# A change to a kernel

A Trainium2 kernel in raw Bass. Each change is traced through the code before it is run; then its result is given, and at the end why.

## The inputs

From the reference program:

~~~python
kernel_name = 'mk_gnn_resnorm_d2_gnn_r32_a20d9f'
~~~

The reference program's inputs, by name, type and shape:

~~~text
x: float32 [50000, 96]
src: int32 [50000]
dst: int32 [50000]
edge_attr_96: float32 [50000, 96]
edge_weight: float32 [50000]
L0_gnn_W_edge: float32 [96, 96]
L0_gnn_b_edge: float32 [96]
L0_gnn_eps: float32 []
L0_gnn_W1: float32 [96, 96]
L0_gnn_b1: float32 [96]
L0_gnn_W2: float32 [96, 96]
L0_gnn_b2: float32 [96]
~~~

## The kernel

This version passes the check below. Parts that the changes do not touch are left out, as marked.

~~~python
import concourse.bass as bass
from concourse import mybir
from contextlib import ExitStack
def gnn_kernel(nc, x, src, dst, edge_attr, edge_weight, w_edge_t, b_edge, eps, w1_t, b1, w2_t, b2, out):
    fp32 = mybir.dt.float32
    i32 = mybir.dt.int32
    ALU = mybir.AluOpType
    ACT = mybir.ActivationFunctionType
    ENG = mybir.EngineType
    N, D = x.shape
    assert N == src.shape[0]
    P = 128
    G = 5
    BLK = G * P
    NB = N // BLK
    TAIL = N - NB * BLK
    NT = NB * G + 1
    PAIRS = NB // 2
    assert NB % 2 == 0 and 0 < TAIL <= P and NB < P
    WIDTHS = (2, 3, 4)
    WIDE = WIDTHS[-1]
    ROWS = (NB + 1) * BLK
    SPARE = BLK
    DIV, SHIFT = -(-1024 // G), 10
    assert all(t * DIV >> SHIFT == t // G for t in range(NT))
    ENTRY = 8
    SPAN, FIT = G, G + 1
    LEAD = 2
    REACH = G * (LEAD + 1) - WIDE
    LN_EPS = 1e-5
    BANK = 512
    def short(i, s):
        return isinstance(i, int) and 2 * i + s == NB
    def by_block(a, i, s):
        if short(i, s):
            return a[NB * BLK:N, :]
        return a[0:NB * BLK, :].rearrange("(b p g) d -> b p (g d)", p=P, g=G)[2 * i + s, :, :]
    def by_tile(a, i, s):
        if short(i, s):
            return a[NB * BLK:N, :].rearrange("(g p) d -> p g d", g=1)
        return a[0:NB * BLK, :].rearrange("(b g p) d -> b p g d", p=P, g=G)[2 * i + s, :, :, :]
    def table_block(t, i, s):
        return t[0:ROWS, :].rearrange("(b p g) d -> b p (g d)", p=P, g=G)[2 * i + s, :, :]
    def as_row(a, i, s):
        if short(i, s):
            return a.rearrange("(o n) -> o n", o=1)[:, NB * BLK:N].to_broadcast([TAIL, TAIL])
        r = a[0:NB * BLK].rearrange("(b o n) -> b o n", o=1, n=BLK)[2 * i + s, :, :]
        return r.to_broadcast([P, BLK])
    col = lambda a: a.rearrange("(n o) -> n o", o=1)
    src_c, dst_c, w_c = col(src), col(dst), col(edge_weight)
    table = [nc.dram_tensor(f"table{k}", [ROWS + SPARE, D], fp32, kind="Internal").ap() for k in range(2)]
    local_dram = nc.dram_tensor("local_dram", [N], fp32, kind="Internal").ap()
    h_dram = nc.dram_tensor("h_dram", [N, D], fp32, kind="Internal").ap()
    plan_dram = nc.dram_tensor("plan_dram", [NB + 1, ENTRY], i32, kind="Internal").ap()
    ctx = ExitStack()
    with ctx:
        def sb(name, shape, dt=fp32):
            return ctx.enter_context(nc.sbuf_tensor(name, shape, dt))
        def pb(name, shape):
            return ctx.enter_context(nc.psum_tensor(name, shape, fp32))
        def sem(name):
            return ctx.enter_context(nc.semaphore(name))
        ident = sb("ident", [P, P])
        after = sb("after", [P, BLK], mybir.dt.bfloat16)
# ... lines 65 to 72 left out
        eps1 = sb("eps1", [P, 1])
# ... lines 74 to 81 left out
        WORK = 9632
# ... lines 83 to 99 left out
            def __init__(self, tensor, at=0):
                self.tensor, self.at = tensor, at
            def take_one(self, width, dt):
                self.at += width
                return self.tensor[:, self.at - width:self.at].bitcast(dt)
            def take(self, width, dt=fp32):
                a = self.tensor[:, self.at:self.at + 2 * width]
                self.at += 2 * width
                if dt is not fp32:
                    a = a.bitcast(dt)
                return a.rearrange("p (s w) -> p s w", s=2)
# ... lines 111 to 113 left out
        def places(groups):
            found = {}
            for a, z in groups:
                for k in range(a, z):
                    for g in range(k, z):
                        found[k, g] = len(found) * P
            return found
        HOT = WORK - G * WIDE * P
        hot = [work[:, HOT + g * WIDE * P:HOT + (g + 1) * WIDE * P] for g in range(G)]
        hot1 = [count_up] + hot[1:]
        F = Buffers()
        F.groups = [(0, 3), (3, G)]
        F.tri = places(F.groups)
        a = Area(work)
        F.attr, F.got, F.pre, F.msg = (a.take(G * D) for _ in range(4))
        assert a.at <= HOT
        a = Area(work)
        F.xin, F.hin = a.take(G * D), a.take_one(G * D, fp32).unsqueeze(1).to_broadcast([P, 2, G * D])
        F.key_row, F.local_row = [a.take_one(BLK, i32)] * 2, a.take(BLK)
        F.same, F.msg1, F.sums = a.take(len(F.tri) * P), a.take(G * D), a.take(G * D)
        assert a.at <= HOT + WIDE * P
        a = Area(work)
        F.ain, F.bin, F.ab, F.res = (a.take(G * D) for _ in range(4))
        a = Area(nodes)
        M = Buffers()
        M.groups = [(0, G)]
        M.tri = places(M.groups)
        M.attr, M.got, M.pre, M.msg, M.sums = (a.take(G * D) for _ in range(5))
        M.msg1 = M.msg
        M.key_row, M.same = [a.take_one(BLK, i32), a.take_one(BLK, i32)], a.take(len(M.tri) * P)
        M.xin, M.ain, M.hin, M.y, M.res, M.fin = (a.take(G * D) for _ in range(6))
        assert a.at <= NT * D
        count_i = hot[0].bitcast(i32)
# ... lines 147 to 164 left out
        F.out_ps, F.sum_ps = [tot_ps[1]] * 2, [tot_ps[0]] * 2
        M.out_ps, M.sum_ps = mid, tot_ps
        F.back, M.back = 1, 2
        s_pool_go = sem("s_pool_go")
        s_sp_go = sem("s_sp_go")
# ... lines 170 to 172 left out
        s_iota = sem("s_iota")
        s_number = sem("s_number")
        s_eps = sem("s_eps")
        s_zero = sem("s_zero")
# ... lines 177 to 211 left out
        class Node:
            def __init__(self, tag):
                two = lambda name: [sem(f"{tag}_{name}{s}") for s in range(2)]
                self.x_in, self.stored = two("x_in"), two("stored")
                self.h = sem(f"{tag}_h")
                self.tp = sem(f"{tag}_tp")
                self.ts = sem(f"{tag}_ts")
                self.hid_mm = sem(f"{tag}_hid_mm")
                self.hid = sem(f"{tag}_hid")
                self.out_mm = sem(f"{tag}_out_mm")
                self.ab = sem(f"{tag}_ab")
                self.y = sem(f"{tag}_y")
                self.stats = sem(f"{tag}_stats")
                self.mv = sem(f"{tag}_mv")
                self.std = sem(f"{tag}_std")
                self.rstd = sem(f"{tag}_rstd")
                self.res = sem(f"{tag}_res")
                self.kept = two("kept")
                self.shift = sem(f"{tag}_shift")
        e0, e1 = Edge("e0"), Edge("e1")
        n0, n1 = Node("n0"), Node("n1")
        def had(i, s, back):
            return not isinstance(i, int) or 2 * i + s >= back
        def size(i, s):
            return (1, TAIL) if short(i, s) else (G, P)
        def steps(eng, *stages):
            lead = max(ahead for ahead, _ in stages)
            behind = max(0, -min(ahead for ahead, _ in stages))
            def step(i, s):
                for ahead, stage in stages:
                    o = s + ahead
                    if not isinstance(i, int) or 0 <= 2 * i + o <= NB:
                        stage(i + o // 2, o % 2)
            start = 1 + (behind + 1) // 2
            end = (NB - 2 - lead) // 2 + 1
            for n in range(-lead, 2 * start):
                step(n // 2, n % 2)
            with eng.Fori(start, end) as i:
                step(i, 0)
                step(i, 1)
            for n in range(2 * end, NB + 1 + behind):
                step(n // 2, n % 2)
        def put_before(eng, e, m, i, s):
            for q, (a, z) in enumerate(m.groups):
                eng.wait_ge(e.put_done[s][q], 16 * (z - a) * i)
        def put_all(eng, e, m):
            for s in range(2):
                for q, (a, z) in enumerate(m.groups):
                    eng.wait_ge(e.put_done[s][q], 16 * (z - a) * PAIRS + (16 if s == q == 0 else 0))
        def gathered(i, s):
            return 16 * G * i + 16 if short(i, s) else 16 * G * (i + 1)
        def entry_of(i, s, a, b):
            at = (2 * i + s) * ENTRY
            return plan[:, bass.ds(at + a, b - a)] if not isinstance(i, int) else plan[:, at + a:at + b]
        def edge_cols(a, i, s):
            at, n = (2 * i + s) * G, size(i, s)[0]
            return a[:, bass.ds(at, n)] if not isinstance(i, int) else a[:, at:at + n]
        def by_span(eng, span, by_width, widths=WIDTHS):
            if len(widths) == 1:
                by_width(widths[0])
                return
            with eng.If(span < widths[0]):
                by_width(widths[0])
            with eng.Else():
                by_span(eng, span, by_width, widths[1:])
        def own(i, s):
            at, width = (2 * i + s) * G * D, size(i, s)[0] * D
            return nodes[:, bass.ds(at, width)] if not isinstance(i, int) else nodes[:, at:at + width]
        def y_of(m, i, s):
            return own(i, s) if m is F else m.y[:, s, :]
        def window(first, w):
            return nodes[:, bass.ds(first * D, w * D)]
        CLEARS = 2 * (NB + 2)
        AHEAD = LEAD + 2
        block = ctx.enter_context(nc.Block())
        @block.sync
        def _(sp):
            reps = BLK // TAIL
            assert reps * TAIL == BLK
            for rows_1d, to, done in ((dst, tile_dst, s_dst), (src, tile_src, s_rows), (edge_weight, tile_w, s_rows)):
                sp.dma_start(to[0:NB, :], rows_1d[0:NB * BLK].rearrange("(b n) -> b n", n=BLK)).then_inc(done, 16)
                sp.dma_start(to[NB:NB + 1, :].rearrange("o (r n) -> o r n", r=reps),
                             rows_1d[NB * BLK:N].rearrange("(o r n) -> o r n", o=1, r=1)
                             .to_broadcast([1, reps, TAIL])).then_inc(done, 16)
            sp.dma_start(we[0:D, :], w_edge_t).then_inc(s_wts, 16)
            sp.dma_start(we[D:D + 1, :], b_edge).then_inc(s_wts, 16)
            sp.dma_start(w1[:, :], w1_t).then_inc(s_wts, 16)
            sp.dma_start(w2[0:D, :], w2_t).then_inc(s_wts, 16)
            sp.dma_start(w2[D:D + 1, :], b2).then_inc(s_wts, 16)
            sp.dma_start(b1c[:, :], b1).then_inc(s_wts, 16)
            sp.dma_start(eps1[:, :], eps.to_broadcast([P, 1])).then_inc(s_wts, 16)
            sp.wait_ge(s_entry, 2)
            sp.dma_start(plan_dram, entry[0:NB + 1, :]).then_inc(s_plan_out, 16)
# ... lines 305 to 307 left out
            def load_keys(e, m, key_1d, key, i, s):
                tiles, rows = size(i, s)
                sp.dma_start(key_col[0:rows, s, 0:tiles], by_block(key, i, s)).then_inc(e.key_in[s], 16)
                sp.dma_start(m.key_row[s][0:rows, 0:tiles * rows], as_row(key_1d, i, s)).then_inc(e.key_in[s], 16)
            def general_load0(i, s):
                tiles, rows = size(i, s)
                if had(i, s, 2):
                    done = 2 * i + s - 1
                    sp.wait_ge(e0.attr_tp, done)
                    sp.wait_ge(e0.put_ready, done)
                    sp.sem_inc(s_sp_go, 1)
                    sp.wait_ge(e0.got_in[s], 16 * G * i)
                sp.dma_start(get_col[0:rows, s, 0:tiles], by_block(src_c, i, s)).then_inc(e0.get_in[s], 16)
                load_keys(e0, M, dst, dst_c, i, s)
                sp.dma_start(M.attr[0:rows, s, 0:tiles * D], by_block(edge_attr, i, s)).then_inc(e0.load_in[s], 16)
# ... lines 323 to 333 left out
            def general_nodes(i, s):
                tiles, rows = size(i, s)
                if had(i, s, 2):
                    sp.wait_ge(n0.y, 2 * i + s - 1)
                sp.dma_start(M.xin[0:rows, s, 0:tiles * D], by_block(x, i, s)).then_inc(n0.x_in[s], 16)
                sp.dma_start(M.ain[0:rows, s, 0:tiles * D], by_block(table[0], i, s)).then_inc(n0.x_in[s], 16)
            def general_end(i, s):
                tiles, rows = size(i, s)
                if had(i, s, 2):
                    sp.wait_ge(n1.res, 2 * i + s - 1)
                sp.dma_start(M.fin[0:rows, s, 0:tiles * D], by_block(table[1], i, s)).then_inc(n1.x_in[s], 16)
            def fast_load0(i, s):
                tiles, rows = size(i, s)
                if had(i, s, 2):
                    sp.wait_ge(e0.attr_tp, 2 * i + s - 1)
                sp.dma_start(F.attr[0:rows, s, 0:tiles * D].rearrange("p (g d) -> p g d", g=tiles),
                             by_tile(edge_attr, i, s)).then_inc(e0.load_in[s], 16)
            def fast_nodes(i, s):
                tiles, rows = size(i, s)
                if had(i, s, 2):
                    sp.wait_ge(n0.kept[s], 16 * i)
                    sp.sem_inc(s_sp_go, 1)
                sp.dma_start(F.xin[0:rows, s, 0:tiles * D].rearrange("p (g d) -> p g d", g=tiles),
                             by_tile(x, i, s)).then_inc(n0.x_in[s], 16)
            def keep_x(i, s):
                tiles, rows = size(i, s)
                sp.wait_ge(n0.h, 2 * i + s + 1)
                sp.sem_inc(s_sp_go, 1)
                sp.dma_start(own(i, s)[0:rows, :], F.xin[0:rows, s, 0:tiles * D]).then_inc(n0.kept[s], 16)
            def fast_keys(i, s):
                tiles, rows = size(i, s)
                if had(i, s, 1):
                    sp.wait_ge(e1.matched, 2 * i + s)
                    sp.sem_inc(s_sp_go, 1)
                sp.dma_start(F.key_row[s][0:rows, 0:tiles * rows], as_row(src, i, s)).then_inc(e1.key_in[s], 16)
            def fast_local(i, s):
                tiles, rows = size(i, s)
                if had(i, s, 2):
                    sp.wait_ge(e1.hot, 10 * i + 5 * s - 5)
                    sp.sem_inc(s_sp_go, 1)
                r = as_row(local_dram, i, s)
                if short(i, s):
                    r = local_dram.rearrange("(o n) -> o n", o=1)[:, NB * BLK:N].to_broadcast([P, TAIL])
                sp.dma_start(F.local_row[:, s, 0:tiles * rows], r).then_inc(e1.load_in[s], 16)
            def fast_end(i, s):
                tiles, rows = size(i, s)
                if had(i, s, 2):
                    sp.wait_ge(n1.ab, 2 * i + s - 1)
                for k, buf in enumerate((F.ain, F.bin)):
                    sp.dma_start(buf[0:rows, s, 0:tiles * D],
                                 table_block(table[k], i, s)[0:rows, 0:tiles * D]).then_inc(n1.x_in[s], 16)
            sp.wait_ge(s_plan, 16)
            sp.wait_ge(s_span, 1)
            fits = sp.value_load(span_all[0:1, 0:1], min_val=0, max_val=NT)
            with sp.If(fits < WIDE):
# ... lines 389 to 396 left out
                sp.wait_ge(e0.win_add, NB * G + 1)
                steps(sp, (AHEAD + 2, keep_x), (AHEAD + 3, fast_nodes), (3, fast_local), (2, fast_keys))
                put_all(sp, e1, F)
                steps(sp, (0, fast_end))
            with sp.Else():
# ... lines 402 to 407 left out
                steps(sp, (0, general_end))
        @block.gpsimd
        def _(pool):
            nc.gpsimd.memset(ident[:, :], 1.0).then_inc(s_const, 1)
            nc.gpsimd.memset(after[:, :], 1.0).then_inc(s_const, 1)
            nc.gpsimd.iota(number_i[:, :], pattern=[[P, G]], base=0, channel_multiplier=1).then_inc(s_iota, 1)
            nc.gpsimd.iota(count_i, pattern=[[1, WIDE * P]], base=0, channel_multiplier=0).then_inc(s_iota, 1)
            pool.wait_ge(s_const, 2)
            nc.gpsimd.affine_select(out=ident[:, :], in_=ident[:, :], compare_op=ALU.is_equal, fill=0.0,
                                    base=0, pattern=[[-1, P]], channel_multiplier=1).then_inc(s_const, 1)
            nc.gpsimd.affine_select(out=after[:, :], in_=after[:, :], compare_op=ALU.is_ge, fill=0.0,
                                    base=0, pattern=[[1, BLK]], channel_multiplier=-1).then_inc(s_const, 1)
            def gather(e, rows_of, to, i, s):
                tiles, rows = size(i, s)
                after_i, after_s = i + (s + 1) // 2, (s + 1) % 2
                if to is F.got:
                    pool.wait_ge(s_get, 2 * i + s + 1)
                else:
                    pool.wait_ge(e.get_in[s], 16 * (i + 1))
                if had(i, s, 2):
                    pool.wait_ge(e.added if e is e0 else e.msg_ready, 2 * i + s - 1)
                pool.sem_inc(s_pool_go, 1)
                for g in range(tiles):
                    nc.gpsimd.indirect_dma_start(
                        to[0:rows, s, g * D:(g + 1) * D], None, rows_of,
                        bass.IndirectOffsetOnAxis(ap=get_col[0:rows, s, g:g + 1], axis=0),
                    ).then_inc(e.got_in[s], 16)
                    if to is F.got and g == G // 2:
                        get_rows(after_i, after_s)
            def get_rows(i, s):
                tiles, rows = size(i, s)
                if had(i, s, 2):
                    pool.wait_ge(e0.got_in[s], 16 * G * i)
                nc.gpsimd.tensor_copy(get_col[0:rows, s, 0:tiles],
                                      edge_cols(src_col, i, s)[0:rows, :]).then_inc(s_get, 1)
            def scatter(e, m, into, i, s):
                tiles, rows = size(i, s)
                for q, (a, z) in enumerate(m.groups):
                    if a >= tiles:
                        continue
                    pool.wait_ge(s_cleared, 16 * CLEARS)
                    if had(i, s, 1):
                        pool.wait_ge(e.put_done[1 - s][q], 16 * (z - a) * (i + s))
                    pool.wait_ge(e.put_ready, 2 * i + s + 1)
                    pool.wait_ge(e.sums_ready, 2 * i + s + 1)
                    pool.sem_inc(s_pool_go, 1)
                    for g in range(a, min(z, tiles)):
                        nc.gpsimd.indirect_dma_start(
                            into[q], bass.IndirectOffsetOnAxis(ap=put_col[0:rows, s, g:g + 1], axis=0),
                            m.sums[0:rows, s, g * D:(g + 1) * D], None, compute_op=ALU.add,
                        ).then_inc(e.put_done[s][q], 16)
            def add_tables(i, s):
                tiles, rows = size(i, s)
                pool.wait_ge(n1.x_in[s], 32 * (i + 1))
                if had(i, s, 2):
                    pool.wait_ge(n1.y, 2 * i + s - 1)
                nc.gpsimd.tensor_tensor(F.ab[0:rows, s, 0:tiles * D], F.ain[0:rows, s, 0:tiles * D],
                                        F.bin[0:rows, s, 0:tiles * D], ALU.add).then_inc(n1.ab, 1)
            pool.wait_ge(s_span, 1)
            fits = pool.value_load(span_all[0:1, 0:1], min_val=0, max_val=NT)
            with pool.If(fits < WIDE):
                pool.wait_ge(s_cols, 3)
                pool.wait_ge(s_local, 32)
                get_rows(0, 0)
                steps(pool, (0, lambda *b: gather(e0, x, F.got, *b)))
                steps(pool, (0, lambda *b: scatter(e1, F, table, *b)))
                steps(pool, (0, add_tables))
            with pool.Else():
                steps(pool, (1, lambda *b: gather(e0, x, M.got, *b)), (0, lambda *b: scatter(e0, M, (table[0],), *b)))
                pool.wait_ge(n0.stored[1], 32 * PAIRS)
                pool.wait_ge(n0.stored[0], 32 * PAIRS + 32)
                steps(pool, (1, lambda *b: gather(e1, h_dram, M.got, *b)), (0, lambda *b: scatter(e1, M, (table[1],), *b)))
        @block.scalar
        def _(act):
            def clear(i, s):
                for t in table:
                    act.dma_start(table_block(t, i, s), zeros[:, :]).then_inc(s_cleared, 16)
                    if short(i, s):
                        act.dma_start(t[ROWS:ROWS + SPARE, :].rearrange("(p g) d -> p (g d)", g=G),
                                      zeros[:, :]).then_inc(s_cleared, 16)
            def attr_to_sbuf(i, s):
                tiles, rows = size(i, s)
                m = (tiles - 1) * P + rows
                act.wait_ge(e0.attr_tp, 2 * i + s + 1)
                if had(i, s, 2):
                    act.wait_ge(e0.ea_mm, 2 * i + s - 1)
                nc.scalar.copy(attr_t[s][0:D, 0:m], wide[s][0:D, 0:m]).then_inc(e0.attr_ts, 1)
            def sums_to_sbuf(e, m, i, s):
                tiles, rows = size(i, s)
                act.wait_ge(e.sum_mm, 2 * i + s + 1)
                if had(i, s, 2):
                    put_before(act, e, m, i, s)
                nc.scalar.copy(m.sums[0:rows, s, 0:tiles * D], m.sum_ps[s][0:rows, 0:tiles * D]).then_inc(e.sums_ready, 1)
            def messages0(m, i, s):
                tiles, rows = size(i, s)
                act.wait_ge(e0.added, 2 * i + s + 1)
                if had(i, s, 2):
                    if m is F:
                        act.wait_ge(e0.win_mm, 10 * i + 5 * s - 5)
                    else:
                        act.wait_ge(e0.sum_mm, 2 * i + s - 1)
                nc.scalar.activation(m.msg[0:rows, s, 0:tiles * D], m.pre[0:rows, s, 0:tiles * D],
                                     ACT.Relu).then_inc(e0.msg_ready, 1)
            def messages1(i, s):
                tiles, rows = size(i, s)
                act.wait_ge(e1.win_mm, 10 * i + 5 * s + tiles)
                if had(i, s, 2):
                    act.wait_ge(e1.sum_mm, 2 * i + s - 1)
                for g in range(tiles):
                    ins = nc.scalar.activation(F.msg1[0:rows, s, g * D:(g + 1) * D], mid[s][0:rows, g * D:(g + 1) * D],
                                               ACT.Copy, scale=edge_cols(w_col, i, s)[0:rows, g:g + 1])
                ins.then_inc(e1.msg_ready, 1)
            def turned_to_sbuf(i, s):
                tiles, rows = size(i, s)
                m = (tiles - 1) * P + rows
                act.wait_ge(n0.tp, 2 * i + s + 1)
                if had(i, s, 1):
                    act.wait_ge(n0.hid_mm, 2 * i + s)
                nc.scalar.copy(h_t[:, 0:m], wide[0][0:D, 0:m]).then_inc(n0.ts, 1)
            def hidden_to_sbuf(i, s):
                tiles, rows = size(i, s)
                m = (tiles - 1) * P + rows
                act.wait_ge(n0.hid_mm, 2 * i + s + 1)
                if had(i, s, 2):
                    act.wait_ge(n0.out_mm, 2 * i + s - 1)
                nc.scalar.activation(hid_t[s][0:D, 0:m], wide[1][0:D, 0:m], ACT.Relu,
                                     bias=b1c[:, 0:1]).then_inc(n0.hid, 1)
            def root(n, i, s):
                tiles, rows = size(i, s)
                act.wait_ge(n.mv, 2 * i + s + 1)
                if had(i, s, 2):
                    act.wait_ge(n.rstd, 2 * i + s - 1)
                nc.scalar.activation(std[0:rows, s, 0:tiles],
                                     mv[0:rows, s, 0:2 * tiles].rearrange("p (g k) -> p g k", k=2)[:, :, 1],
                                     ACT.Sqrt, bias=lneps[0:rows, 0:1]).then_inc(n.std, 1)
            def normalize(n, y, to, i, s):
                tiles, rows = size(i, s)
                act.wait_ge(n.shift, 2 * i + s + 1)
                for g in range(tiles):
                    ins = nc.scalar.activation(to[0:rows, g * D:(g + 1) * D], y[0:rows, g * D:(g + 1) * D],
                                               ACT.Identity, scale=rstd[0:rows, s, g:g + 1],
                                               bias=shift[0:rows, s, g:g + 1])
                ins.then_inc(n.res, 1)
            def end(m, tiled, i, s):
                if had(i, s, 2):
                    act.wait_ge(n1.stored[s], 16 * i)
                normalize(n1, own(i, s) if m is F else m.fin[:, s, :], m.res[:, s, :], i, s)
                store(n1, m.res, (out,), tiled, i, s)
            def end0(i, s):
                if had(i, s, 2):
                    act.wait_ge(n0.stored[s], 32 * i)
                normalize(n0, M.y[:, s, :], M.res[:, s, :], i, s)
                store(n0, M.res, (h_dram, table[1][0:N, :]), False, i, s)
            def store(n, res, tables, tiled, i, s):
                tiles, rows = size(i, s)
                act.wait_ge(n.res, 2 * i + s + 1)
                for t in tables:
                    if tiled:
                        act.dma_start(by_tile(t, i, s), res[0:rows, s, 0:tiles * D]
                                      .rearrange("p (g d) -> p g d", g=tiles)).then_inc(n.stored[s], 16)
                    else:
                        act.dma_start(by_block(t, i, s), res[0:rows, s, 0:tiles * D]).then_inc(n.stored[s], 16)
            act.wait_ge(s_eps, 1)
            act.wait_ge(s_zero, 1)
            act.wait_ge(s_span, 1)
            fits = act.value_load(span_all[0:1, 0:1], min_val=0, max_val=NT)
            half = NT // 2 * D
            with act.If(fits < WIDE):
                nc.scalar.activation(nodes[:, half:NT * D].rearrange("p (r w) -> p r w", w=D),
                                     zeros[:, 0:D].unsqueeze(1).to_broadcast([P, (NT * D - half) // D, D]),
                                     ACT.Copy).then_inc(s_nodes0, 1)
                steps(act, (3, attr_to_sbuf), (1, lambda *b: messages0(F, *b)), (3, clear))
                steps(act, (0, messages1), (AHEAD + 1, hidden_to_sbuf),
                      (AHEAD - 1, lambda *b: normalize(n0, own(*b), own(*b), *b)),
                      (-1, lambda *b: sums_to_sbuf(e1, F, *b)), (AHEAD + 2, turned_to_sbuf),
                      (AHEAD, lambda *b: root(n0, *b)))
                steps(act, (1, lambda *b: root(n1, *b)), (0, lambda *b: end(F, True, *b)))
            with act.Else():
                steps(act, (0, clear))
                steps(act, (1, attr_to_sbuf), (0, lambda *b: messages0(M, *b)), (0, lambda *b: sums_to_sbuf(e0, M, *b)))
                steps(act, (1, turned_to_sbuf), (1, hidden_to_sbuf), (0, lambda *b: root(n0, *b)), (-1, end0))
                steps(act, (0, lambda *b: sums_to_sbuf(e1, M, *b)))
                steps(act, (1, lambda *b: root(n1, *b)), (0, lambda *b: end(M, False, *b)))
            act.wait_ge(n1.stored[1], 16 * PAIRS)
            act.wait_ge(n1.stored[0], 16 * PAIRS + 16)
        @block.vector
        def _(dve):
            nc.vector.memset(zeros[:, :], 0.0).then_inc(s_zero, 1)
            nc.vector.memset(attr_t[0][D:D + 1, :], 1.0).then_inc(s_ones, 1)
            nc.vector.memset(attr_t[1][D:D + 1, :], 1.0).then_inc(s_ones, 1)
            nc.vector.memset(lneps[:, :], LN_EPS).then_inc(s_eps, 1)
            nc.vector.memset(entry[0:NB + 1, :], 0).then_inc(s_step, 1)
            dve.wait_ge(s_dst, 32)
# ... lines 601 to 620 left out
            nc.vector.scalar_tensor_tensor(out=past[0:NB + 1, :], in0=number_i[0:NB + 1, 0:1], scalar=-float(G),
                                           in1=furthest[0:NB + 1, :], op0=ALU.mult, op1=ALU.add).then_inc(s_step, 1)
            dve.wait_ge(s_step, 11)
            nc.vector.tensor_scalar(misfit[0:NB + 1, :], past[0:NB + 1, :], float(REACH), float(WIDE),
                                    ALU.is_gt, ALU.mult).then_inc(s_step, 1)
            dve.wait_ge(s_step, 12)
            dve.wait_ge(s_entry, 1)
            nc.vector.tensor_tensor(entry[0:NB + 1, FIT:FIT + 1], entry[0:NB + 1, SPAN:SPAN + 1], misfit[0:NB + 1, :],
                                    ALU.max).then_inc(s_entry, 1)
            nc.vector.tensor_copy(window_row[:, :], number_i[:, 0:WIDE]).then_inc(s_number, 1)
            nc.vector.tensor_scalar(spare_row[:, :], number_i[:, 0:G], float(ROWS), None, ALU.add).then_inc(s_number, 1)
            nc.vector.tensor_copy(count_up[:, :], count_i).then_inc(s_number, 1)
            dve.wait_ge(s_wts, 16 * 7)
            nc.vector.tensor_scalar(eps1[:, :], eps1[:, :], 1.0, None, ALU.add).then_inc(s_number, 1)
            dve.wait_ge(s_number, 4)
            dve.wait_ge(s_const, 4)
            dve.wait_ge(s_plan, 16)
# ... lines 638 to 640 left out
            def match(e, m, tiled, i, s):
                tiles, rows = size(i, s)
                dve.wait_ge(e.key_in[s], (16 if tiled else 32) * (i + 1))
                if had(i, s, 2):
                    dve.wait_ge(e.sum_mm, 2 * i + s - 1)
                own_key = edge_cols(src_col, i, s) if tiled else key_col[:, s, 0:tiles]
                keys = m.key_row[s][0:rows, 0:tiles * rows]
                by_g = keys.rearrange("k (g p) -> k g p" if tiled else "k (p g) -> k g p", g=tiles)
                for g in range(tiles):
                    end_ = min(tiles, next(z for a, z in m.groups if a <= g < z))
                    n = end_ - g
                    out_ = m.same[0:rows, s, m.tri[g, g]:m.tri[g, g] + (n - 1) * P + rows]
                    ins = nc.vector.scalar_tensor_tensor(
                        out=out_.rearrange("k (g p) -> k g p", g=n),
                        in0=by_g[:, g:end_, :], scalar=own_key[0:rows, g:g + 1],
                        in1=after[0:rows, 0:(n - 1) * P + rows].rearrange("k (g p) -> k g p", g=n),
                        op0=ALU.is_equal, op1=ALU.mult, accum_out=count[0:rows, s, g:g + 1])
                ins.then_inc(e.matched, 1)
            def pick_last(e, tiled, i, s):
                tiles, rows = size(i, s)
                own_key = edge_cols(src_col, i, s) if tiled else key_col[:, s, 0:tiles]
                off = edge_cols(key_off, i, s)[0:rows, :]
                if not tiled:
                    off = off_spare[0:rows, s, 0:tiles]
                    nc.vector.tensor_tensor(off, own_key[0:rows, :], spare_row[0:rows, 0:tiles],
                                            ALU.subtract).then_inc(s_first, 1)
                    dve.wait_ge(s_first, 2 * i + s + (1 if e is e0 else NB + 2))
                dve.wait_ge(e.matched, 2 * i + s + 1)
                nc.vector.scalar_tensor_tensor(
                    out=off_last[0:rows, s, 0:tiles], in0=count[0:rows, s, 0:tiles], scalar=1.0, in1=off,
                    op0=ALU.is_equal, op1=ALU.mult).then_inc(e.dve, 1)
            def aim(e, m, i, s):
                tiles, rows = size(i, s)
                dve.wait_ge(e.dve, 2 * i + s + 1)
                if had(i, s, 2):
                    put_before(dve, e, m, i, s)
                nc.vector.tensor_tensor(put_col[0:rows, s, 0:tiles], off_last[0:rows, s, 0:tiles],
                                        spare_row[0:rows, 0:tiles], ALU.add).then_inc(e.put_ready, 1)
            def add_x(m, i, s):
                tiles, rows = size(i, s)
                dve.wait_ge(e0.ea_mm, 2 * i + s + 1)
                dve.wait_ge(e0.got_in[s], gathered(i, s))
                if had(i, s, 2):
                    dve.wait_ge(e0.msg_ready, 2 * i + s - 1)
                nc.vector.tensor_tensor(m.pre[0:rows, s, 0:tiles * D], mid[s][0:rows, 0:tiles * D],
                                        m.got[0:rows, s, 0:tiles * D], ALU.add).then_inc(e0.added, 1)
            def to_columns():
                dve.wait_ge(s_rows, 64)
                cut = lambda a: a.rearrange("b (g n) -> b g n", g=G)
                nc.vector.scalar_tensor_tensor(
                    out=cut(tile_f[0:NB + 1, 0:BLK]), in0=entry[0:NB + 1, 0:G].unsqueeze(2).to_broadcast([NB + 1, G, P]),
                    scalar=-float(P), in1=cut(tile_dst[0:NB + 1, :]), op0=ALU.mult, op1=ALU.add).then_inc(s_float, 1)
                nc.vector.tensor_copy(tile_f[0:NB + 1, BLK:2 * BLK], tile_src[0:NB + 1, :]).then_inc(s_float, 1)
                for k, to in enumerate((local_col, src_col, w_col)):
# ... lines 695 to 700 left out
            def windows_of(i, s):
                at = entry_of(i, s, 0, ENTRY)
                _, v = nc.values_load_multi_w_load_instructions(
                    at[0:1, 0:SPAN + 1], engines=(ENG.DVE,), min_val=0, max_val=NT - WIDE,
                    skip_runtime_bounds_check_because="the plan holds windows inside the nodes")
                return v[0:G], v[SPAN]
            def mark(i, s, g):
                rows = size(i, s)[1]
                if had(i, s, 1):
                    dve.wait_ge(e0.win_mm, 10 * i + 5 * s + g - 4)
                nc.vector.tensor_scalar(hot[g][0:rows, :], count_up[0:rows, :], edge_cols(local_col, i, s)[0:rows, g:g + 1], None,
                                        ALU.is_equal).then_inc(e0.hot, 1)
            def window_sums(i, s):
                tiles, rows = size(i, s)
                after_i, after_s = i + (s + 1) // 2, (s + 1) % 2
                ahead = 0 if short(i, s) else size(after_i, after_s)[0]
                first, span = windows_of(i, s)
                def by_width(w):
                    for g in range(tiles):
                        t = 10 * i + 5 * s + g
                        dve.wait_ge(e0.win_mm, t + 1)
                        if had(i, s, 1) or g >= 1:
                            dve.wait_ge(e0.win_add, t)
                        nc.vector.tensor_tensor(window(first[g], w), window(first[g], w),
                                                tot_ps[(s + g) % 2][:, 0:w * D], ALU.add).then_inc(e0.win_add, 1)
                        if g < ahead:
                            mark(after_i, after_s, g)
                by_span(dve, span, by_width)
            def layer1_columns():
                dve.wait_ge(s_cleared, 16 * CLEARS)
                width = (NB + 1) * G
                node = local_col[:, :].bitcast(i32)
                tile_ = count_up[:, 0:width].bitcast(i32)
                block_ = key_off.bitcast(i32)
                nc.vector.tensor_copy(node, src_col[:, :]).then_inc(s_first, 1)
                dve.wait_ge(s_first, 1)
                nc.vector.tensor_scalar(tile_, node, P.bit_length() - 1, None, ALU.arith_shift_right).then_inc(s_first, 1)
                dve.wait_ge(s_first, 2)
                nc.vector.tensor_scalar(node, node, P - 1, None, ALU.bitwise_and).then_inc(s_first, 1)
                nc.vector.tensor_scalar(block_, tile_, float(DIV), None, ALU.mult).then_inc(s_first, 1)
                dve.wait_ge(s_first, 4)
                nc.vector.tensor_scalar(block_, block_, SHIFT, None, ALU.arith_shift_right).then_inc(s_first, 1)
                nc.vector.scalar_tensor_tensor(out=tile_, in0=node, scalar=float(G), in1=tile_,
                                               op0=ALU.mult, op1=ALU.add).then_inc(s_first, 1)
                dve.wait_ge(s_first, 6)
                nc.vector.scalar_tensor_tensor(out=key_off, in0=block_, scalar=float(BLK - G), in1=tile_,
                                               op0=ALU.mult, op1=ALU.add).then_inc(s_first, 1)
                dve.wait_ge(s_first, 7)
                by_block_ = key_off.rearrange("p (b g) -> p b g", g=G)
                nc.vector.tensor_tensor(by_block_, by_block_, spare_row[:, :].unsqueeze(1).to_broadcast([P, NB + 1, G]),
                                        ALU.subtract).then_inc(s_first, 1)
                dve.wait_ge(s_first, 8)
            def form_h(m, i, s):
                tiles, rows = size(i, s)
                dve.wait_ge(n0.x_in[s], (32 if m is M else 16) * (i + 1))
                if had(i, s, m.back):
                    dve.wait_ge(n0.tp, 2 * i + s + 1 - m.back)
                sums = m.ain[0:rows, s, 0:tiles * D] if m is M else own(i, s)[0:rows, :]
                nc.vector.scalar_tensor_tensor(
                    out=m.hin[0:rows, s, 0:tiles * D], in0=m.xin[0:rows, s, 0:tiles * D], scalar=eps1[0:rows, 0:1],
                    in1=sums, op0=ALU.mult, op1=ALU.add).then_inc(n0.h, 1)
            def residual(m, i, s):
                tiles, rows = size(i, s)
                dve.wait_ge(n0.out_mm, 2 * i + s + 1)
                if m is F:
                    dve.wait_ge(n0.kept[s], 16 * (i + 1))
                elif had(i, s, 2):
                    dve.wait_ge(n0.res, 2 * i + s - 1)
                x_in = own(i, s)[0:rows, :] if m is F else m.xin[0:rows, s, 0:tiles * D]
                nc.vector.tensor_tensor(y_of(m, i, s)[0:rows, 0:tiles * D], m.out_ps[s][0:rows, 0:tiles * D],
                                        x_in, ALU.add).then_inc(n0.y, 1)
            def statistics(n, y, i, s):
                tiles, rows = size(i, s)
                for g in range(tiles):
                    ins = nc.vector.bn_stats(out=stats[0:rows, s, 6 * g:6 * g + 6], in_=y[0:rows, g * D:(g + 1) * D])
                ins.then_inc(n.stats, 1)
            def mean_and_variance(n, i, s):
                tiles, rows = size(i, s)
                dve.wait_ge(n.stats, 2 * i + s + 1)
                if had(i, s, 2):
                    dve.wait_ge(n.shift, 2 * i + s - 1)
                dve.sem_inc(s_dve_go, 1)
                for g in range(tiles):
                    ins = nc.vector.bn_aggr(out=mv[0:rows, s, 2 * g:2 * g + 2], in_=stats[0:rows, s, 6 * g:6 * g + 6])
                ins.then_inc(n.mv, 1)
            def invert_root(n, i, s):
                tiles, rows = size(i, s)
                dve.wait_ge(n.std, 2 * i + s + 1)
                if had(i, s, 2):
                    dve.wait_ge(n.res, 2 * i + s - 1)
                nc.vector.reciprocal(rstd[0:rows, s, 0:tiles], std[0:rows, s, 0:tiles]).then_inc(n.rstd, 1)
            def shifts(n, i, s):
                tiles, rows = size(i, s)
                dve.wait_ge(n.rstd, 2 * i + s + 1)
                nc.vector.scalar_tensor_tensor(
                    out=shift[0:rows, s, 0:tiles], in0=mv[0:rows, s, 0:2 * tiles].rearrange("p (g k) -> p g k", k=2)[:, :, 0],
                    scalar=-1.0, in1=rstd[0:rows, s, 0:tiles], op0=ALU.mult, op1=ALU.mult).then_inc(n.shift, 1)
            def statistics0(m, i, s):
                dve.wait_ge(n0.y, 2 * i + s + 1)
                dve.sem_inc(s_dve_go, 1)
                statistics(n0, y_of(m, i, s), i, s)
            def weigh(i, s):
                tiles, rows = size(i, s)
                dve.wait_ge(e1.load_in[s], 16 * (i + 1))
                dve.wait_ge(e1.got_in[s], gathered(i, s))
                if had(i, s, 2):
                    dve.wait_ge(e1.sum_mm, 2 * i + s - 1)
                cut3 = lambda a: a[0:rows, s, 0:tiles * D].rearrange("p (g d) -> p g d", g=tiles)
                nc.vector.tensor_tensor(cut3(M.msg), cut3(M.got),
                                        wgt[0:rows, s, 0:tiles].unsqueeze(2).to_broadcast([rows, tiles, D]),
                                        ALU.mult).then_inc(e1.msg_ready, 1)
            def window_marks(i, s):
                tiles, rows = size(i, s)
# ... lines 814 to 818 left out
                def by_width(w):
                    for g in range(tiles):
                        if had(i, s, 1):
                            dve.wait_ge(e1.win_mm, 10 * i + 5 * s + g - 4)
                        nc.vector.tensor_tensor(
                            hot1[g][:, 0:w * P].rearrange("p (j e) -> p j e", j=w)[:, :, 0:rows],
                            F.local_row[:, s, g * P:g * P + rows].unsqueeze(1).to_broadcast([P, w, rows]),
                            window_row[:, 0:w].unsqueeze(2).to_broadcast([P, w, rows]),
                            ALU.is_equal).then_inc(e1.hot, 1)
                by_span(dve, span, by_width)
            def add_h(i, s):
                tiles, rows = size(i, s)
                dve.wait_ge(n1.ab, 2 * i + s + 1)
                nc.vector.tensor_tensor(own(i, s)[0:rows, :], F.ab[0:rows, s, 0:tiles * D],
                                        own(i, s)[0:rows, :], ALU.add).then_inc(n1.y, 1)
            def statistics1(i, s):
                dve.wait_ge(n1.y, 2 * i + s + 1)
                dve.sem_inc(s_dve_go, 1)
                statistics(n1, own(i, s), i, s)
            def general_statistics(i, s):
                dve.wait_ge(n1.x_in[s], 16 * (i + 1))
                statistics(n1, M.fin[:, s, :], i, s)
            dve.wait_ge(s_rows, 64)
            dve.wait_ge(s_span, 1)
            fits = dve.value_load(span_all[0:1, 0:1], min_val=0, max_val=NT)
            half = NT // 2 * D
            with dve.If(fits < WIDE):
                to_columns()
                nc.vector.memset(nodes[:, 0:half], 0.0).then_inc(s_nodes0, 1)
                dve.wait_ge(s_nodes0, 2)
                for g in range(G):
                    mark(0, 0, g)
                steps(dve, (1, lambda *b: add_x(F, *b)), (0, window_sums))
                dve.wait_ge(e0.win_add, NB * G + 1)
                layer1_columns()
                steps(dve, (AHEAD, lambda *b: residual(F, *b)), (AHEAD + 2, lambda *b: form_h(F, *b)),
                      (AHEAD - 1, lambda *b: shifts(n0, *b)), (0, lambda *b: pick_last(e1, True, *b)),
                      (AHEAD, lambda *b: statistics0(F, *b)), (1, window_marks),
                      (AHEAD, lambda *b: mean_and_variance(n0, *b)), (1, lambda *b: match(e1, F, True, *b)),
                      (0, lambda *b: aim(e1, F, *b)), (AHEAD, lambda *b: invert_root(n0, *b)))
                steps(dve, (1, add_h), (0, lambda *b: invert_root(n1, *b)), (1, statistics1),
                      (0, lambda *b: shifts(n1, *b)), (1, lambda *b: mean_and_variance(n1, *b)))
            with dve.Else():
                steps(dve, (1, lambda *b: match(e0, M, False, *b)), (0, lambda *b: pick_last(e0, False, *b)),
                      (0, lambda *b: add_x(M, *b)), (0, lambda *b: aim(e0, M, *b)))
                steps(dve, (1, lambda *b: form_h(M, *b)), (0, lambda *b: residual(M, *b)),
                      (0, lambda *b: statistics0(M, *b)), (0, lambda *b: mean_and_variance(n0, *b)),
                      (-1, lambda *b: invert_root(n0, *b)), (-1, lambda *b: shifts(n0, *b)))
                steps(dve, (1, lambda *b: match(e1, M, False, *b)), (0, weigh),
                      (0, lambda *b: pick_last(e1, False, *b)), (0, lambda *b: aim(e1, M, *b)))
                steps(dve, (1, general_statistics), (1, lambda *b: mean_and_variance(n1, *b)),
                      (0, lambda *b: invert_root(n1, *b)), (0, lambda *b: shifts(n1, *b)))
        @block.tensor
        def _(pe):
            pe.wait_ge(s_const, 4)
            pe.wait_ge(s_wts, 16 * 7)
            pe.wait_ge(s_ones, 2)
            def turn_attr(m, i, s):
                tiles, rows = size(i, s)
                pe.wait_ge(e0.load_in[s], 16 * (i + 1))
                if had(i, s, 2):
                    pe.wait_ge(e0.attr_ts, 2 * i + s - 1)
                for g in range(tiles):
                    ins = nc.tensor.transpose(wide[s][0:D, g * P:g * P + rows], m.attr[0:rows, s, g * D:(g + 1) * D],
                                              ident[0:rows, 0:rows])
                ins.then_inc(e0.attr_tp, 1)
            def edge_linear(i, s):
                tiles, rows = size(i, s)
                pe.wait_ge(e0.attr_ts, 2 * i + s + 1)
                if had(i, s, 2):
                    pe.wait_ge(e0.added, 2 * i + s - 1)
                for g in range(tiles):
                    ins = nc.tensor.matmul(mid[s][0:rows, g * D:(g + 1) * D], attr_t[s][:, g * P:g * P + rows],
                                           we[:, :], start=True, stop=True)
                ins.then_inc(e0.ea_mm, 1)
# ... lines 894 to 911 left out
            def window_gather(i, s):
# ... lines 913 to 917 left out
                done = 2 * i + s + LEAD + 1
                pe.wait_ge(n0.res, min(done, NB + 1) if isinstance(i, int) else done)
                if had(i, s, 2):
                    pe.wait_ge(e1.msg_ready, 2 * i + s - 1)
                def by_width(w):
                    for g in range(tiles):
                        pe.wait_ge(e1.hot, 10 * i + 5 * s + g + 1)
                        for j in range(w):
                            ins = nc.tensor.matmul(mid[s][0:rows, g * D:(g + 1) * D], hot1[g][:, j * P:j * P + rows],
                                                   nodes[:, bass.ds(first[g] * D + j * D, D)],
                                                   start=(j == 0), stop=(j == w - 1))
                        ins.then_inc(e1.win_mm, 1)
                by_span(pe, span, by_width)
            def block_sums(e, m, i, s):
                tiles, rows = size(i, s)
                pe.wait_ge(e.matched, 2 * i + s + 1)
                pe.wait_ge(e.msg_ready, 2 * i + s + 1)
                if had(i, s, m.back):
                    pe.wait_ge(e.sums_ready, 2 * i + s + 1 - m.back)
                for g in range(tiles):
                    first = next(a for a, z in m.groups if a <= g < z)
# ... lines 939 to 943 left out
            def turn_h(m, i, s):
                tiles, rows = size(i, s)
                pe.wait_ge(n0.h, 2 * i + s + 1)
                if had(i, s, 1):
                    pe.wait_ge(n0.ts, 2 * i + s)
                for g in range(tiles):
                    ins = nc.tensor.transpose(wide[0][0:D, g * P:g * P + rows], m.hin[0:rows, s, g * D:(g + 1) * D],
                                              ident[0:rows, 0:rows])
                ins.then_inc(n0.tp, 1)
            def hidden(i, s):
                tiles, rows = size(i, s)
                n = (tiles - 1) * P + rows
                pe.wait_ge(n0.ts, 2 * i + s + 1)
                if had(i, s, 1):
                    pe.wait_ge(n0.hid, 2 * i + s)
                for at in range(0, n, BANK):
                    to = min(n, at + BANK)
                    ins = nc.tensor.matmul(wide[1][0:D, at:to], w1[:, :], h_t[:, at:to], start=True, stop=True)
                ins.then_inc(n0.hid_mm, 1)
            def project(m, i, s):
                tiles, rows = size(i, s)
                pe.wait_ge(n0.hid, 2 * i + s + 1)
                if had(i, s, m.back):
                    pe.wait_ge(n0.y, 2 * i + s + 1 - m.back)
                for g in range(tiles):
                    ins = nc.tensor.matmul(m.out_ps[s][0:rows, g * D:(g + 1) * D], hid_t[s][:, g * P:g * P + rows],
                                           w2[:, :], start=True, stop=True)
                ins.then_inc(n0.out_mm, 1)
# ... lines 972 to 992 left out
def kernel(x, src, dst, edge_attr_96, edge_weight, L0_gnn_W_edge, L0_gnn_b_edge, L0_gnn_eps, L0_gnn_W1, L0_gnn_b1,
# ... lines 994 to 1007 left out
    for name, a in laid_out.items():
        a = np.ascontiguousarray(a)
        arrays[f"in_{name}"] = a
        args.append(nc.dram_tensor(f"in_{name}", a.shape, mb.dt.from_np(a.dtype), kind="ExternalInput").ap())
    out = nc.dram_tensor("out_h", x.shape, mb.dt.float32, kind="ExternalOutput").ap()
# ... lines 1013 to 1016 left out
~~~

## The check

Each version is built for the chip and then run in the instruction-level simulator with its race detector on. The run must end, and the outputs must be finite and agree with the reference within bounds. A version can fail by a data race, a semaphore race, a deadlock, NaN or inf, wrong values, a read of memory that it has not written, or a refusal by the build. The simulator fills memory that was never written with NaN and refuses most reads of bytes that still belong to an earlier tile. The race detector takes semaphore waits and drains, with what follows from them, as order. Queue order serves between TensorE's matmuls and transposes, except in the row-tile case below; on another engine it does not order a compute instruction's write after an earlier compute instruction's read, whatever the distance. It also counts as data races, when nothing orders them, two engines on one PSUM bank and 32-partition quadrant, reads included; two matmuls from different row tiles of one tiling mode into one bank and quadrant; and two Pool instructions in which different Q7 cores both read or both write the same 16 partitions, the cores being counted from each operand's start partition. A wait on an engine's compute instruction covers its earlier compute instructions. Most reads of SBUF or PSUM bytes last written under another tensor's name are refused, padding included.

## Change 1, to the kernel above

~~~diff
--- before.py
+++ after.py
@@ -279,6 +279,15 @@
             return nodes[:, bass.ds(at, width)] if not isinstance(i, int) else nodes[:, at:at + width]
         def y_of(m, i, s):
             return own(i, s) if m is F else m.y[:, s, :]
+        def form_h(m, eng, ops, i, s):
+            tiles, rows = size(i, s)
+            eng.wait_ge(n0.x_in[s], (32 if m is M else 16) * (i + 1))
+            if had(i, s, m.back):
+                eng.wait_ge(n0.tp, 2 * i + s + 1 - m.back)
+            sums = m.ain[0:rows, s, 0:tiles * D] if m is M else own(i, s)[0:rows, :]
+            ops.scalar_tensor_tensor(
+                out=m.hin[0:rows, s, 0:tiles * D], in0=m.xin[0:rows, s, 0:tiles * D], scalar=eps1[0:rows, 0:1],
+                in1=sums, op0=ALU.mult, op1=ALU.add).then_inc(n0.h, 1)
         def window(first, w):
             return nodes[:, bass.ds(first * D, w * D)]
         CLEARS = 2 * (NB + 2)
@@ -470,7 +479,7 @@
                 pool.wait_ge(s_local, 32)
                 get_rows(0, 0)
                 steps(pool, (0, lambda *b: gather(e0, x, F.got, *b)))
-                steps(pool, (0, lambda *b: scatter(e1, F, table, *b)))
+                steps(pool, (AHEAD + 3, lambda *b: form_h(F, pool, nc.gpsimd, *b)), (0, lambda *b: scatter(e1, F, table, *b)))
                 steps(pool, (0, add_tables))
             with pool.Else():
                 steps(pool, (1, lambda *b: gather(e0, x, M.got, *b)), (0, lambda *b: scatter(e0, M, (table[0],), *b)))
@@ -750,15 +759,6 @@
                 nc.vector.tensor_tensor(by_block_, by_block_, spare_row[:, :].unsqueeze(1).to_broadcast([P, NB + 1, G]),
                                         ALU.subtract).then_inc(s_first, 1)
                 dve.wait_ge(s_first, 8)
-            def form_h(m, i, s):
-                tiles, rows = size(i, s)
-                dve.wait_ge(n0.x_in[s], (32 if m is M else 16) * (i + 1))
-                if had(i, s, m.back):
-                    dve.wait_ge(n0.tp, 2 * i + s + 1 - m.back)
-                sums = m.ain[0:rows, s, 0:tiles * D] if m is M else own(i, s)[0:rows, :]
-                nc.vector.scalar_tensor_tensor(
-                    out=m.hin[0:rows, s, 0:tiles * D], in0=m.xin[0:rows, s, 0:tiles * D], scalar=eps1[0:rows, 0:1],
-                    in1=sums, op0=ALU.mult, op1=ALU.add).then_inc(n0.h, 1)
             def residual(m, i, s):
                 tiles, rows = size(i, s)
                 dve.wait_ge(n0.out_mm, 2 * i + s + 1)
@@ -851,7 +851,7 @@
                 steps(dve, (1, lambda *b: add_x(F, *b)), (0, window_sums))
                 dve.wait_ge(e0.win_add, NB * G + 1)
                 layer1_columns()
-                steps(dve, (AHEAD, lambda *b: residual(F, *b)), (AHEAD + 2, lambda *b: form_h(F, *b)),
+                steps(dve, (AHEAD, lambda *b: residual(F, *b)),
                       (AHEAD - 1, lambda *b: shifts(n0, *b)), (0, lambda *b: pick_last(e1, True, *b)),
                       (AHEAD, lambda *b: statistics0(F, *b)), (1, window_marks),
                       (AHEAD, lambda *b: mean_and_variance(n0, *b)), (1, lambda *b: match(e1, F, True, *b)),
@@ -861,7 +861,7 @@
             with dve.Else():
                 steps(dve, (1, lambda *b: match(e0, M, False, *b)), (0, lambda *b: pick_last(e0, False, *b)),
                       (0, lambda *b: add_x(M, *b)), (0, lambda *b: aim(e0, M, *b)))
-                steps(dve, (1, lambda *b: form_h(M, *b)), (0, lambda *b: residual(M, *b)),
+                steps(dve, (1, lambda *b: form_h(M, dve, nc.vector, *b)), (0, lambda *b: residual(M, *b)),
                       (0, lambda *b: statistics0(M, *b)), (0, lambda *b: mean_and_variance(n0, *b)),
                       (-1, lambda *b: invert_root(n0, *b)), (-1, lambda *b: shifts(n0, *b)))
                 steps(dve, (1, lambda *b: match(e1, M, False, *b)), (0, weigh),
~~~

### Trace

1. The hunks, in order.
 - Hunk 1 adds an outer `form_h(m, eng, ops, i, s)`. It touches `n0.x_in`, `n0.tp`, `n0.h`, `m.hin`, `m.xin`, `eps1`, `m.ain` and `own`.
 - Hunk 2 runs it for F on Pool at offset `AHEAD + 3` = 7, before `scatter` at 0.
 - Hunk 3 deletes the Vector definition.
 - Hunk 4 drops the Vector stage at offset 6, so that list's lead falls from 6 to 4.
 - Hunk 5 passes `dve, nc.vector` for M.

2. Names. `form_h` stands after `n0`, `had`, `own` and `eps1`, and before the Block. `nc.vector.scalar_tensor_tensor` with the same keywords is now `ops.scalar_tensor_tensor`. The M call waits on `dve` and issues on `nc.vector`, so the general branch gets the same instruction and waits. No other call of the old three-argument form is printed.

3. Is the operation legal on Pool? All operands are SBUF: `F.hin` and `F.xin` (from `work`), `nodes`, and `eps1` as a [P, 1] scalar. None is in PSUM. They are fp32 and start at partition 0, so the Q7 cores agree on partitions. The Trainium skill (GPSIMD Engine Reference) describes two-input elementwise work on Pool as slow but possible, and names `tensor_tensor`. It does not say whether scalar_tensor_tensor exists there. Nothing printed refuses it, so a residual build risk stays open.

4. Loop bounds. Pool: lead 7, behind 0, `start` = 1, `end` = (NB-9)//2+1. NB is even, so the largest i is (NB-10)/2. At s=1, o=8 the stage gets (i+4, 0), block NB-2, which is full. The SP list already has lead 7 with the same bounds. Vector: lead 4, `end` = (NB-6)//2+1, largest block 2i+5 = NB-1, also full. Block NB is reached only in the Python tail, where `short` is true and `rows` = TAIL. In a loop with i ≥ 1 the block is at least 2, which agrees with `had` returning True.

5. Do the sources exist when Pool reads them? SP runs `sp.wait_ge(e0.win_add, NB * G + 1)` before any `fast_nodes`. Pool waits `n0.x_in[s]` >= 16(i+1), so all window sums in `nodes` precede it. `eps1` gets its 1.0 on Vector before the window sums, and a wait on a Vector compute instruction covers its earlier compute ones. That chain orders `eps1` for Pool without a direct wait.

6. Buffer `F.hin`. It has one copy, at words 2GD to 3GD of `work`, the bytes of `F.got` slot 0 in layer 0. The old gathers were consumed by `add_x`, then messages, products and `win_add`; the same x_in chain covers them. Between blocks, block 0 has no wait, block 1 waits `n0.tp` >= 1, block 7 waits >= 7, and block NB waits >= NB. Each is the preceding transpose, so PE has read the old rows.

7. `F.xin` and `own`. `keep_x` waits `n0.h` >= 2i+s+1 and then copies xin over `own`. The counter now comes from the Pool instruction that reads both, so that write after read is ordered. `fast_nodes` for block b waits `kept[s]` >= 16i, meaning the copy of b-2 is finished. `residual` waits `kept[s]` >= 16(i+1) itself and did not need the removed x_in wait.

8. Which Vector reuse leaned on the removed `n0.x_in` and `n0.tp` waits? `off_last`: `aim(n-2)` reads it and `pick_last(n)` rewrites it. `invert_root(n+2)` follows `aim(n-2)`, and `shifts(n+2)` in step n-1 waits `n0.rstd` for it, so the read is covered. `count` is covered by the same round trip. `mv` has the `n.shift` wait, and `rstd` has `n.res`. `stats` for block b is rewritten after `invert_root(b-2)` waited `std`, which follows the earlier `mv`. `F.same` is guarded by `e1.sum_mm`. None needs the removed pair.

9. Can semaphore counts mix? `x_in[s]` for b+2 is issued only after `kept[s]` for b, which follows `h` for b and thus Pool's wait. `keep_x(b+2)` follows `fast_nodes(b+2)`, which waited the full count for b. Partial DMA counts never overlap. `n0.h` has one incrementing engine per branch, Pool or Vector.

10. Could form_h on Pool block scatter for ever? Prologue: Pool issues form_h 0 to 6, then form_h(7), then scatter(0). SP has `fast_nodes(0)` at n=-7 and `fast_nodes(7)` at n=0. Before that one, SP step -1 has `fast_local(2)` waiting `e1.hot` >= 5 and `fast_keys(1)` waiting `matched` >= 1. Both come from Vector step -1, `window_marks(0)` and `match(0)`, which need no scatter.

11. Middle, step n: form_h(n+7) needs x_in of n+7. SP step n-1 needs marks and match of block n, from Vector step n-1. The scatter wait there is in `aim(n-1)`, through `put_before`, and it reaches block n-3. scatter(n-3) stands earlier on Pool. form_h(n+7) also needs `tp` for n+6.

12. The PE stage list is left out, so its order is tested through the passing schedule. scatter(n) needs `sums_ready(n)`, made in ACT step n+1, after `turned_to_sbuf(n+6)` in step n, which waits the transpose of n+6. So that transpose already had to be possible before scatter(n), and Pool's wait for it closes no cycle.

13. The opposite direction: form_h(n+6) now stands behind scatter(n-2), which needs `put_ready` and `sums_ready` of n-2. The old form_h(n+6) stood in Vector step n, behind `invert_root(n+3)` of step n-1. That waited `std(n+3)` from ACT `root(n+3)`, which follows `sums_to_sbuf(n-2)`. `aim(n-2)` was earlier too. The new prerequisites were therefore already prerequisites. What is added is scatter's own wait on earlier DMAs and on `s_cleared`, both issued before.

14. Tail and reuse. form_h(NB) comes before scatter(NB-7). `F.bin` later covers the hin bytes. SP loads it after `put_all`; the last scatter needs `sums_ready`, whose ACT producer follows `turned_to_sbuf(NB)` with its `tp` wait. PE's last read of hin is therefore ordered. `F.ab` follows `n1.x_in`, on the same chain.

15. Arithmetic and PSUM. The formula `(xin * eps1) + sums` is the same in fp32. No PSUM bank gains a user. `wide[0]` is rewritten by `turn_h` after `n0.h`, whose chain contains the end of layer 0.

16. Weighing. No data race, count mix-up or cycle follows from the printed lines. The riskiest new access is Pool's overwrite of the single `F.hin`, closed by `eng.wait_ge(n0.tp, 2 * i + s + 1 - m.back)`; its new place ahead of scatter is closed by steps 11 to 13. What remains is chiefly whether the build takes the operation on Pool. The forecast is a pass.

Verdict before the run: it passes the check (chance of passing: 78 in 100).

### Result

The version was refused by the build.

~~~text
ValueError: I-707: Engine Pool is invalid for TensorScalarPtr instruction. Must be DVE. A scalar_tensor_tensor runs only on the Vector engine (DVE), and the compiler refuses the program. Use nc.vector.scalar_tensor_tensor
  line 248, in steps: step(n // 2, n % 2)
  line 244, in step: stage(i + o // 2, o % 2)
  line 482, in <lambda>: steps(pool, (AHEAD + 3, lambda *b: form_h(F, pool, nc.gpsimd, *b)), (0, lambda *b: scatter(e1, F, table, *b)))
  line 288, in form_h: ops.scalar_tensor_tensor(
~~~

## Trying a fix

The build refuses `ops.scalar_tensor_tensor(` because hunk 2 passes `nc.gpsimd` as `ops`: the message names Pool as invalid for TensorScalarPtr and DVE as required. Step 3 left this risk open and weighed it too lightly. The M call passes `nc.vector` and is legal; no other printed Pool call uses this operation. The repair must keep F on Pool, so the expression needs operations Pool takes. `add_tables` already issues `nc.gpsimd.tensor_tensor`; one such multiply by broadcast `eps1` and one add suffice. A `tensor_scalar` with the pointer `eps1` might meet the same refusal. The add reads `F.hin` just after the multiply writes it, so it needs a completion wait. A separate counter leaves `n0.h` at one increment per block.

~~~diff
--- before.py
+++ after.py
@@ -175,4 +175,5 @@
         s_eps = sem("s_eps")
         s_zero = sem("s_zero")
+        s_scaled = sem("s_scaled")
         s_cleared = sem("s_cleared")
         s_nodes0 = sem("s_nodes0")
@@ -286,7 +287,13 @@
                 eng.wait_ge(n0.tp, 2 * i + s + 1 - m.back)
             sums = m.ain[0:rows, s, 0:tiles * D] if m is M else own(i, s)[0:rows, :]
-            ops.scalar_tensor_tensor(
-                out=m.hin[0:rows, s, 0:tiles * D], in0=m.xin[0:rows, s, 0:tiles * D], scalar=eps1[0:rows, 0:1],
-                in1=sums, op0=ALU.mult, op1=ALU.add).then_inc(n0.h, 1)
+            h, x_in = m.hin[0:rows, s, 0:tiles * D], m.xin[0:rows, s, 0:tiles * D]
+            if m is F:
+                ops.tensor_tensor(h, x_in, eps1[0:rows, 0:1].to_broadcast([rows, tiles * D]),
+                                  ALU.mult).then_inc(s_scaled, 1)
+                eng.wait_ge(s_scaled, 2 * i + s + 1)
+                ops.tensor_tensor(h, h, sums, ALU.add).then_inc(n0.h, 1)
+            else:
+                ops.scalar_tensor_tensor(out=h, in0=x_in, scalar=eps1[0:rows, 0:1],
+                                         in1=sums, op0=ALU.mult, op1=ALU.add).then_inc(n0.h, 1)
         def window(first, w):
             return nodes[:, bass.ds(first * D, w * D)]
~~~

Pool then receives only `tensor_tensor`, with all operands in SBUF from partition 0. `s_scaled` orders the add after the multiply, and `n0.h` still marks the finished block, so `keep_x` and `turn_h` keep their meaning. The new wait depends only on Pool's preceding instruction and closes no cycle. Remaining risks are the zero-step `eps1` operand, one more semaphore and a schedule or race fault hidden by the refusal. A pass is likely. Chance of passing: 80 in 100.

The patched version passed the check.

The pass confirms that the build takes the two `tensor_tensor` instructions on Pool, broadcast `eps1` included; the patched version was not run on a chip. It cures the fault for the check and keeps F on Pool, giving up the fused instruction for two with a wait between. The build took both branches, but which one the run took is not shown; the detector judged the order of the two Pool instructions only if it was the F branch. No other printed place needs mending.

## Why change 1 failed

The rule that decides the case comes from the build: a `scalar_tensor_tensor` is accepted for the Vector engine alone, whatever its operands, counts and waits. Before the change every printed use, `form_h` for both F and M included, was issued on `nc.vector`, which kept these lines within the rule.

On a chip. The build refuses this version, so no program exists and nothing reaches a chip.

The trace in hindsight. Step 3 went wrong. It asked whether the operation is legal on Pool, checked memory, dtype and start partition, and then leaned on "Nothing printed refuses it". A remark on two-input elementwise work was stretched from `tensor_tensor` to an instruction with two tensors, a per-partition scalar and two ALU operations. Step 16 named the gap as the main remaining risk, yet the forecast stayed a pass.

The printed kernel gave a warning, though not a proof. The printed Pool compute instructions were `memset`, `iota`, `affine_select`, `tensor_copy` and `tensor_tensor`. The change was therefore the first printed use of this operation on Pool.

One argument in step 8 also fails. Its round trip through `invert_root(n+2)` and `shifts(n+2)` does not exist for the last two blocks, n = NB-1 and NB, because those stages stop at block NB. The conclusion for `off_last` and `count` still stands through the `e.matched` waits in `pick_last`: `match(n)` is issued after `aim(n-2)`, and `pick_last(n-1)`, which stands before `match(n)`, waits for `match(n-1)`, issued after `pick_last(n-2)`.

The patched version keeps `form_h` ahead of `scatter` on Pool, with the same `x_in` and `tp` waits, and passed. The run showed no second fault in the branch it took. Steps 5 and 6, on which the order of `eps1` and the reuse of `F.hin` rest, hold against the code.

To carry over. When a change moves an instruction to another engine, settle first that this exact operation exists there: legal operands and a legal `tensor_tensor` on Pool do not make `scalar_tensor_tensor` legal on it.
